# A change to a kernel

A Trainium2 kernel in raw Bass. Each change is traced through the code before it is run; then its result is given, and at the end why.

## The inputs

From the reference program:

~~~python
kernel_name = 'mk_decoder_postln_d1_seqx_r4_4b40fe'
~~~

The reference program's inputs, by name, type and shape:

~~~text
x: float32 [4, 1024, 256]
ctx_1024: float32 [4, 64, 256]
L0_attn_Wq: float32 [256, 256]
L0_attn_bq: float32 [256]
L0_attn_Wk: float32 [256, 256]
L0_attn_bk: float32 [256]
L0_attn_Wv: float32 [256, 256]
L0_attn_bv: float32 [256]
L0_attn_Wo: float32 [256, 256]
L0_attn_bo: float32 [256]
L0_xattn_Wq: float32 [256, 256]
L0_xattn_bq: float32 [256]
L0_xattn_Wkv: float32 [512, 256]
L0_xattn_bkv: float32 [512]
L0_xattn_Wo: float32 [256, 256]
L0_xattn_bo: float32 [256]
L0_ffn_ln1_w: float32 [256]
L0_ffn_ln1_b: float32 [256]
L0_ffn_w_qkv: float32 [256, 768]
L0_ffn_w_proj: float32 [256, 256]
L0_ffn_ln2_w: float32 [256]
L0_ffn_ln2_b: float32 [256]
L0_ffn_gate_w: float32 [256, 8]
L0_ffn_gate_b: float32 [8]
L0_ffn_w1: float32 [8, 256, 1024]
L0_ffn_w2: float32 [8, 1024, 256]
~~~

## The kernel

This version passes the check below. Parts that the changes do not touch are left out, as marked.

~~~python
from contextlib import ExitStack
import numpy as np
import concourse.bass as bass
from concourse import mybir
F32 = mybir.dt.float32
BF16 = mybir.dt.bfloat16
I32 = mybir.dt.int32
U32 = mybir.dt.uint32
ALU = mybir.AluOpType
ACT = mybir.ActivationFunctionType
AX = mybir.AxisListType
ds = bass.ds
B, S, D, H = 4, 1024, 256, 16
DK = D // H
P = 128
TPB = S // P
NT = B * TPB
# ... lines 18 to 23 left out
class Chain:
    def __init__(self, eng, sem, base=0):
        self.eng, self.sem, self.base, self.n = eng, sem, base, 0
    def link(self, ins):
        self.n += 1
        ins.then_inc(self.sem, 1)
        self.eng.wait_ge(self.sem, self.base + self.n)
def autocorrelation(nc, ctx, t, dram):
    def sb(name, shape, dt=F32):
        return ctx.enter_context(nc.sbuf_tensor("sb_" + name, shape, dt))
    def sem(name):
        return ctx.enter_context(nc.semaphore(name))
    X, ps = t["X"], t["ps"]
# ... lines 37 to 81 left out
    fold_steps, cross_steps, corr_steps, dve_steps, sort_steps = (sem("a_" + n) for n in (
# ... lines 83 to 85 left out
    with nc.Block() as block:
# ... lines 87 to 120 left out
        def _(pe):
# ... lines 122 to 134 left out
            def batch(b, last):
                pe.wait_ge(spectrum_T, 6 * (b + 1))
                for f in range(8):
                    r, q = f // 4, f % 4
                    if f < 4 and f % 2 == 0:
                        pe.wait_ge(corr_done, 2 + KT * b - 1 + f // 2)
                    elif f >= 4:
                        pe.wait_ge(qk_copied, 8 * b + f - 3)
                    for k in range(KT):
                        mm = pe.matmul(ps[4 + f % 4][:, :], xfT[:, k, r, q * P:(q + 1) * P], w_qk[:, k, :],
                                       start=(k == 0), stop=(k == KT - 1 and f != 3))
                    if f == 3:
                        mm = pe.matmul(ps[7][:, :], f0[:, :], b_qk[:, :], start=False, stop=True)
                    mm.then_inc(qk_done, 1)
                if not last:
                    forward(b + 1)
                pe.wait_ge(cross_done, b + 2)
                for c in range(KT):
                    cs = slice(c * P, (c + 1) * P)
                    for n, f in enumerate((0, 1, 4, 5)):
                        pe.matmul(ps[4 + 2 * c][:, :], cross[:, f, cs], inv_odd[:, n, :], start=(n == 0), stop=(n == 3))
                    for h in range(2):
                        for n in range(2):
                            mm = pe.matmul(ps[5 + 2 * c][:, h * 256:(h + 1) * 256], cross[:, 2 + h + 4 * n, cs],
                                           inv_even[:, 2 * h + n, :], start=(n == 0), stop=(n == 1))
                    mm.then_inc(inv_done, 1)
# ... lines 161 to 204 left out
        def _(act):
# ... lines 206 to 215 left out
            def batch(b, last):
                act.wait_ge(cross_done, b + 1)
                for f in range(8):
                    act.wait_ge(qk_done, 8 * b + f + 1)
                    act.activation(qk[:, f, :], ps[4 + f % 4][:, :], ACT.Identity).then_inc(qk_copied, 1)
                if not last:
                    turned(b + 1)
# ... lines 223 to 245 left out
        def _(dve):
# ... lines 247 to 255 left out
            def batch(b, last):
                if not last:
                    dve.wait_ge(spectrum, 4 * (b + 1))
                    folding(b + 1)
                dve.wait_ge(qk_copied, 8 * (b + 1))
                ch = Chain(dve, cross_steps, 4 * b)
                qr, kr, qi, ki = qk[:, 0:4, 0:D], qk[:, 0:4, D:2 * D], qk[:, 4:8, 0:D], qk[:, 4:8, D:2 * D]
                dve.tensor_tensor(cross[:, 4:8, :], qi, kr, ALU.mult)
                ch.link(dve.tensor_tensor(prod[:, :, :], qr, ki, ALU.mult))
                ch.link(dve.tensor_tensor(cross[:, 4:8, :], cross[:, 4:8, :], prod[:, :, :], ALU.subtract))
                dve.tensor_tensor(cross[:, 0:4, :], qr, kr, ALU.mult)
                ch.link(dve.tensor_tensor(prod[:, :, :], qi, ki, ALU.mult))
                ch.link(dve.tensor_tensor(cross[:, 0:4, :], cross[:, 0:4, :], prod[:, :, :], ALU.add))
                dve.tensor_copy(cross[0:1, 7, :], prod[0:1, 3, :])
                dve.tensor_tensor(cross[0:1, 3, :], qk[0:1, 3, 0:D], qk[0:1, 3, D:2 * D],
                                  ALU.mult).then_inc(cross_done, 1)
                ch = Chain(dve, corr_steps, 2 * KT * b)
                for c in range(KT):
                    dve.wait_ge(inv_done, KT * b + c + 1)
                    ch.link(dve.tensor_copy(prod[:, c, :], ps[5 + 2 * c][:, 256:512]))
                    dve.tensor_tensor(uv[:, c, 0, :], ps[5 + 2 * c][:, 0:256], prod[:, c, :], ALU.add)
                    ch.link(dve.tensor_tensor(uv[:, c, 1, :], prod[:, c, :], ps[5 + 2 * c][:, 0:256], ALU.subtract))
                    odd = ps[4 + 2 * c][:, :].rearrange("p (r n) -> p r n", r=2)
                    row = corr[:, ds(b * KT + c, 1), :].rearrange("p o (a r n) -> p (o a) r n", a=2, r=2)
                    dve.tensor_tensor(row[:, 0], uv[:, c, :, :], odd, ALU.add)
                    dve.tensor_tensor(row[:, 1], uv[:, c, :, :], odd, ALU.subtract).then_inc(corr_done, 1)
# ... lines 282 to 285 left out
            with dve.Fori(0, B - 1) as b:
                batch(b, False)
            batch(B - 1, True)
            ch = Chain(dve, dve_steps)
            dve.wait_ge(corr_done, 2 + G)
            for g in range(G):
                last = dve.max(m8[:, g, :], corr[:, g, :])
            ch.link(last)
            ch.link(dve.tensor_tensor(d8[:, :, :], m8[:, :, :], m8[:, :, 0:1].broadcast_to([P, G, TOP]), ALU.subtract))
            dve.sem_inc(diffs, 1)
            ch.link(dve.tensor_reduce(tail[:, 0:1], d8[:, :, TOP - 1], AX.X, ALU.max))
            dve.tensor_scalar(tail[:, 1:2], tail[:, 0:1], EXP_ZERO, None, ALU.is_ge).then_inc(tail_local, 1)
            dve.wait_ge(v_in, 80)
            for c in range(KT):
                dve.wait_ge(v_copied, c + 1)
                dve.tensor_tensor(
                    vblk[:, c, :, :].rearrange("p b (h i) -> p b h i", h=8),
                    vT[:, c, :].rearrange("p (b i) -> p b i", b=B).unsqueeze(2).broadcast_to([P, B, 8, DK]),
                    head_mask[:, :].unsqueeze(1).unsqueeze(3).broadcast_to([P, B, 8, DK]), ALU.mult).then_inc(vblk_done, 1)
# ... lines 305 to 307 left out
            ch.link(dve.tensor_reduce(wsum[:, :], e8[:, :, :], AX.X, ALU.add))
            ch.link(dve.reciprocal(wrec[:, :], wsum[:, :]))
            dve.wait_ge(zeroed, 2)
            ch.link(dve.tensor_tensor(w_sort[:, :, 0:TOP], e8[:, :, :],
                                      wrec[:, :].unsqueeze(2).broadcast_to([P, G, TOP]), ALU.mult))
# ... lines 313 to 315 left out
            with dve.If(general > 0):
                gs = Chain(dve, sort_steps)
                gs.link(dve.tensor_scalar(neg_m[:, :], m8[:, :, 0], -1.0, None, ALU.mult))
                STEPS = S // TOP
                for g in range(G):
                    with dve.Fori(0, STEPS) as i:
                        st = Chain(dve, sort_steps, 1 + g * STEPS * 2 + i * 2)
                        st.link(dve.max(cur8[:, :], corr[:, g, :]))
                        dve.tensor_copy(w_sort[:, g, ds(i * TOP, TOP)], cur8[:, :])
                        st.link(dve.match_replace(corr[:, g, :], cur8[:, :], corr[:, g, :], LOWEST))
                    dve.sem_inc(sorted_done, 1)
                for g in range(G):
                    dve.wait_ge(gen_exps, g + 1)
                    gs2 = Chain(dve, sort_steps, 1 + G * STEPS * 2 + g)
                    gs2.link(dve.reciprocal(wrec[:, g:g + 1], wsum[:, g:g + 1]))
                    dve.tensor_scalar(w_sort[:, g, :], w_sort[:, g, :], wrec[:, g:g + 1], None,
                                      ALU.mult).then_inc(gen_weights, 1)
                for b in range(B):
                    for i in range(1, TPB):
                        n = b * (TPB - 1) + i - 1
                        dve.wait_ge(gen_y, n + 1)
                        dve.tensor_tensor(X[:, b * TPB + i, :], X[:, b * TPB + i, :], ps[n % 4][:, 0:D],
                                          ALU.add).then_inc(gen_added, 1)
                dve.wait_ge(gen_added, B * (TPB - 1))
                dve.nop()
            dve.sem_inc(weights, 1)
            for b in range(B):
                dve.wait_ge(y_done, b + 1)
# ... lines 344 to 356 stand in the diff
def cross_attention(nc, ctx, t, dram):
    def sb(name, shape, dt=F32):
        return ctx.enter_context(nc.sbuf_tensor("sb_b_" + name, shape, dt))
    def sem(name):
        return ctx.enter_context(nc.semaphore("b_" + name))
    X, ps, pz, ident, neg_half = t["X"], t["ps"], t["pz"], t["ident"], t["neg_half"]
    C = dram["ctxT"].shape[1] // B
    HP = H // 2
# ... lines 365 to 375 left out
    ones_row = sb("ones_row", [1, P])
# ... lines 377 to 379 left out
    stats = sb("stats", [P, TPB, 6])
    mv = sb("mv", [P, TPB, 2])
    rstd = sb("rstd", [P, TPB])
    xs = sb("xs", [P, TPB, D])
# ... lines 384 to 391 left out
    w_in = sem("w_in")
    zeroed, k_done, k_copied, v_done = sem("zeroed"), sem("k_done"), sem("k_copied"), sem("v_done")
    kblk_done, vblk_done = sem("kblk_done"), sem("vblk_done")
    dve_steps = sem("dve_steps")
    spare = t["spare"]
    var_done, rstd_done, xs_done, xT_done, xT_copied, q_done, q_copied = (sem(n) for n in (
        "var_done", "rstd_done", "xs_done", "xT_done", "xT_copied", "q_done", "q_copied"))
    scores, shifted, probs, probsT, probsT_copied, pv, y_done, yT_done, yT_copied, out_done, res_done = (
        sem(n) for n in ("scores", "shifted", "probs", "probsT", "probsT_copied", "pv", "y_done", "yT_done",
                         "yT_copied", "out_done", "res_done"))
    loads = [
# ... lines 403 to 413 left out
    with nc.Block() as block:
        @block.sync
        def _(sp):
            for dst, src in loads:
                sp.dma_start(dst, src).then_inc(w_in, 16)
# ... lines 419 to 504 left out
        def _(act):
# ... lines 506 to 516 left out
            with act.Fori(0, B) as b:
# ... lines 518 to 526 left out
                for s in range(TPB + 2):
# ... lines 528 to 540 left out
                    if s < TPB:
                        act.wait_ge(shifted, n0 + s + 1)
                        act.activation(pr[:, s % 2, :, :], pr[:, s % 2, :, :], ACT.Exp,
                                       scale=float(DK) ** -0.5).then_inc(probs, 1)
        @block.vector
        def _(dve):
# ... lines 547 to 555 left out
            LINKS = 3 + 2 * TPB
            with dve.Fori(0, B) as b:
                n0 = b * TPB
                ch = Chain(dve, dve_steps, b * LINKS)
                tiles = X[:, ds(n0, TPB), :]
# ... lines 561 to 563 left out
                for n in range(TPB):
                    tp = dve.tensor_scalar(xs[:, n, :], tiles[:, n, :], mv[:, n, 0:1], rstd[:, n:n + 1],
                                           ALU.subtract, ALU.mult)
                tp.then_inc(xs_done, 1)
                for s in range(TPB + 2):
                    u, v = s - 1, s - 2
                    if s < TPB:
# ... lines 571 to 575 left out
                        dve.tensor_tensor(pr[:, s % 2, :, :], sc,
                                          mx[:, s % 2, :].unsqueeze(2).broadcast_to([P, H, C]), ALU.subtract).then_inc(shifted, 1)
                    if 0 <= u < TPB:
                        dve.wait_ge(pv, n0 + u + 1)
                        o = ps[6][:, 0:H * (DK + 1)].rearrange("p (h d) -> p h d", h=H)
                        ch.link(dve.reciprocal(rec[:, u % 2, :], o[:, :, DK]))
                        if u >= 2:
                            dve.wait_ge(yT_done, n0 + u - 1)
                        dve.tensor_tensor(y[:, u % 2, :].rearrange("p (h d) -> p h d", h=H), o[:, :, 0:DK],
                                          rec[:, u % 2, :].unsqueeze(2).broadcast_to([P, H, DK]), ALU.mult).then_inc(y_done, 1)
                    if 0 <= v < TPB:
                        dve.wait_ge(out_done, n0 + v + 1)
                        dve.tensor_tensor(tiles[:, v, :], xs[:, v, :], ps[7][:, D:2 * D], ALU.add).then_inc(res_done, 1)
                dve.wait_ge(res_done, 1 + n0 + TPB)
            assert ch.n == LINKS, ch.n
def project_qkv(nc, ctx, t, dram):
    def sb(name, shape, dt=F32):
        return ctx.enter_context(nc.sbuf_tensor("sb_c_" + name, shape, dt))
    def sem(name):
        return ctx.enter_context(nc.semaphore("c_" + name))
    X, ps, pz, ident, neg_half, v_all = t["X"], t["ps"], t["pz"], t["ident"], t["neg_half"], t["v_all"]
# ... lines 597 to 599 left out
    stats = sb("stats", [P, TPB, 6])
    mv = sb("mv", [P, TPB, 2])
    rstd = sb("rstd", [P, TPB])
    xs = sb("xs", [P, TPB, D])
    xT = sb("xT", [P, KT, S])
    parts = sb("parts", [P, 2, 3, S], BF16)
    rest = sb("rest", [P, 2, S])
    w_in, dve_steps = sem("w_in"), sem("dve_steps")
    spare = t["spare"]
    var_done, rstd_done, xs_done, xT_done, xT_copied = (sem(n) for n in (
        "var_done", "rstd_done", "xs_done", "xT_done", "xT_copied"))
    qk_done, high_done, rest_done, mid_done, low_done = (sem(n) for n in (
        "qk_done", "high_done", "rest_done", "mid_done", "low_done"))
    stored = [sem("stored0"), sem("stored1")]
    v_done, v_copied = sem("v_done"), sem("v_copied")
    U = 2 * KT
    loads = [(w[:, :, :], dram["w_qkv"].rearrange("(k p) n -> p k n", p=P)),
             (ln_w[:, :], dram["ln1_w"]), (ln_b[:, :], dram["ln1_b"])]
    with nc.Block() as block:
        @block.sync
        def _(sp):
            for q in stored:
                sp.sem_inc(q, 16)
            for dst, src in loads:
                sp.dma_start(dst, src).then_inc(w_in, 16)
            with sp.Fori(0, B) as b:
                for u in range(U):
                    dst = (dram["q_parts"], dram["k_parts"])[u // KT]
                    sp.wait_ge(high_done, U * b + u + 1)
                    sp.wait_ge(mid_done, U * b + u + 1)
                    sp.wait_ge(low_done, U * b + u + 1)
                    for i in range(3):
                        sp.dma_start(dst[i, ds(b * D + (u % KT) * P, P), :], parts[:, u % 2, i, :]).then_inc(stored[u % 2], 16)
            for q in stored:
# ... lines 634 to 651 stand in the diff
            with pe.Fori(0, B) as b:
                pe.wait_ge(xs_done, 2 * (b + 1))
                pe.wait_ge(v_copied, 1 + TPB // 2 * b)
                for n in range(TPB):
                    for k in range(KT):
                        tr = pe.transpose(ps[2 * (n // 4) + k][:, n % 4 * P:(n % 4 + 1) * P],
                                          xs[:, n, k * P:(k + 1) * P], ident[:, :])
                    if n % 4 == 3:
                        tr.then_inc(xT_done, 1)
                pe.wait_ge(xT_copied, 4 * (b + 1))
                for u in range(U):
                    if u >= 2:
                        pe.wait_ge(rest_done, 1 + U * b + u - 1)
                    else:
                        pe.wait_ge(rest_done, 1 + U * b)
# ... lines 667 to 670 left out
                    mm.then_inc(qk_done, 1)
                for n in range(TPB // 2):
                    for r in range(2):
                        i = 2 * n + r
                        for k in range(KT):
                            mm = pe.matmul(ps[n][:, r * D:(r + 1) * D], xT[:, k, i * P:(i + 1) * P],
                                           w[:, k, 2 * D:3 * D], start=(k == 0), stop=(k == KT - 1))
                    mm.then_inc(v_done, 1)
        @block.scalar
# ... lines 680 to 685 stand in the diff
                    for k in range(KT):
                        act.activation(xT[:, k, h * 512:(h + 1) * 512], ps[2 * h + k][:, :], ACT.Identity,
                                       bias=ln_b[:, k:k + 1], scale=ln_w[:, k:k + 1]).then_inc(xT_copied, 1)
                for u in range(U):
                    act.wait_ge(qk_done, U * b + u + 1)
# ... lines 691 to 696 stand in the diff
                                   ps[n][:, :].rearrange("p (r h d) -> p h r d", r=2, h=H), ACT.Identity).then_inc(v_copied, 1)
# ... lines 698 to 716 stand in the diff
                        dve.wait_ge(low_done, U * b + u - 1)
                    dve.scalar_tensor_tensor(out=rest[:, u % 2, :],
# ... lines 719 to 726 stand in the diff
    def sem(name):
        return ctx.enter_context(nc.semaphore("m_" + name))
    ps, ident, v_all, y_all = t["ps"], t["ident"], t["v_all"], t["y_all"]
    HEADS = B * H
    R = 6 * DK
    NB = 4
    q_s = sb("q", [R + 3, NB, S], BF16)
    k_s = sb("k", [R + 3, NB, S], BF16)
    v_s = sb("v", [P, 2, TPB, 32])
    pT = sb("pT", [P, 4, S])
    mx2 = sb("mx2", [P, 2, TPB, 2])
    neg_mx = sb("neg_mx", [P, 2, TPB])
    mxT = sb("mxT", [TPB, P])
    mx_rest = sb("mx_rest", [TPB, P])
    mx_parts = sb("mx_parts", [TPB, 2, 3, P], BF16)
    y_raw = sb("y_raw", [P, 256])
    rec = sb("rec", [P, 8])
    q_in = [sem(f"qk_in{i}") for i in range(NB)]
    max_in = [sem(f"max_in{i}") for i in range(NB)]
# ... lines 746 to 753 stand in the diff
            body(s, s, s // NB, 0)
        with eng.Fori(1, HEADS // NB) as it:
            for q in range(NB):
                body(it * NB + q, q, it, None)
        for s in range(HEADS, HEADS + 3):
            body(s, s % NB, s // NB, HEADS)
    def has(s, lag, edge):
        return edge is None or 0 <= s - lag < HEADS
    def turn(par, it, lag):
        return (par - lag) % NB, it + 1 - (1 if par < lag else 0)
    with nc.Block() as block:
        @block.sync
        def _(sp):
            def load(g, i):
                for dst, src, rows in ((q_s, "q_parts", ((0, 3), (0, 2), (0, 1))), (k_s, "k_parts", (0, 1, 2))):
                    at = 0
                    for n, r in zip((3, 2, 1), rows):
                        for j in range(n):
                            part = (r[0] + j) if src == "q_parts" else r
                            sp.dma_start(dst[at:at + DK, i, :], dram[src][part, ds(g * DK, DK), :]).then_inc(q_in[i], 16)
                            at += DK
            load(0, 0)
            def slot(s, par, it, edge):
                if has(s, -1, edge):
                    if not (edge == 0 and s + 1 < NB):
                        sp.wait_ge(scores2, 2 * TPB * (s + 2 - NB))
                    load(s + 1, (par + 1) % NB)
                if has(s, 1, edge):
                    i, _ = turn(par, it, 1)
                    sp.wait_ge(split_done, s)
                    for r in range(3):
                        sp.dma_start(q_s[R + r:R + r + 1, i, :].rearrange("o (t n) -> o t n", t=TPB),
                                     mx_parts[:, (par - 1) % 2, r, :]).then_inc(max_in[i], 16)
            for s in range(NB):
                slot(s, s, 0, 0)
            with sp.Fori(1, HEADS // NB - 1) as it:
                for q in range(NB):
                    slot(it * NB + q, q, it, None)
# ... lines 792 to 794 left out
        def _(pool):
            pool.memset(v_s[:, :, :, DK + 1:32], 0.0).then_inc(set_up, 1)
            pool.memset(v_s[:, :, :, DK:DK + 1], 1.0).then_inc(set_up, 1)
            pool.wait_ge(set_up, 3)
            def slot(s, par, it, edge):
                if has(s, 2, edge):
                    if not (edge == 0 and s - 4 < 0):
                        pool.wait_ge(pv, TPB * (s - 3))
# ... lines 803 to 808 stand in the diff
            pe.wait_ge(set_up, 3)
            def free_bank(read, g, par, j, edge):
                n = 2 * TPB * par + j
                if n == 0:
                    need = 2 * TPB * g
                elif n < 3:
                    need = 0
                else:
                    need = 2 * TPB * g + j - 2
                if not isinstance(need, int) or need > 0:
                    pe.wait_ge(read, need)
                return n % 3
            def sums(e, par2, m, edge_first):
                if m == 0 and not edge_first:
                    pe.wait_ge(y_copied, e)
                pe.wait_ge(exped, 2 * TPB * e + 2 * (m + 1))
# ... lines 825 to 828 left out
                mm.then_inc(pv, 1)
            def slot(s, par, it, edge):
                one, two, three = has(s, 0, edge), has(s, 2, edge), has(s, 3, edge)
                if one:
                    i, use = turn(par, it, 0)
                    pe.wait_ge(q_in[i], 12 * 16 * use)
                if two:
                    i2, use2 = turn(par, it, 2)
                for k in range(TPB):
                    if one:
                        for h in range(2):
                            j = 2 * k + h
                            bank = free_bank(maxed, s, par, j, edge)
                            pe.matmul(ps[bank][:, :], q_s[0:R, i, k * P:(k + 1) * P],
                                      k_s[0:R, i, h * 512:(h + 1) * 512], start=True, stop=True).then_inc(scores1, 1)
                    if two:
                        e = s - 2
                        if k == 0:
                            pe.wait_ge(max_in[i2], 48 * use2)
                            pe.wait_ge(v_in, e + 1)
                        for h in range(2):
                            j = 2 * k + h
                            bank = 3 + free_bank(exped, e, par, j, edge)
                            mm = pe.matmul(ps[bank][:, :], k_s[:, i2, k * P:(k + 1) * P],
                                           q_s[:, i2, h * 512:(h + 1) * 512], start=True, stop=True)
                            mm.then_inc(scores2, 1)
                    if k < 2:
                        if three:
                            sums(s - 3, (par - 3) % 2, TPB - 2 + k, False)
                    elif two:
                        sums(s - 2, par % 2, k - 2, edge == 0 and s == 2)
                    if k == 1 and has(s, 1, edge):
                        pe.wait_ge(neg_done, s)
                        if not (edge == 0 and s < 4):
                            pe.wait_ge(y_stored, s - 3)
                        pe.transpose(ps[7][0:TPB, 0:P], neg_mx[:, (par - 1) % 2, :], ident[:, :]).then_inc(mxT_done, 1)
                    if k == 4 and three:
                        pe.wait_ge(y_copied, s - 2)
                        if has(s, 1, edge):
                            pe.wait_ge(mxT_read, s)
                        else:
                            pe.wait_ge(y_stored, s - 3)
                        for r in range(2):
                            tr = pe.transpose(ps[7][:, r * P:(r + 1) * P], y_raw[:, r * P:(r + 1) * P], ident[:, :])
                        tr.then_inc(yT_done, 1)
            slots(pe, slot)
        @block.scalar
        def _(act):
            def slot(s, par, it, edge):
                two, three = has(s, 2, edge), has(s, 3, edge)
                for k in range(TPB):
                    if two:
                        e = s - 2
                        for h in range(2):
                            j = 2 * k + h
                            act.wait_ge(scores2, 2 * TPB * e + j + 1)
                            if h == 0 and not (edge == 0 and s == 2 and k < 4):
# ... lines 886 to 891 stand in the diff
                            act.wait_ge(yT_done, s - 3)
                        act.activation(y_raw[:, :], ps[6][:, 0:256], ACT.Identity).then_inc(y_copied, 1)
            slots(act, slot)
        @block.vector
        def _(dve):
# ... lines 897 to 934 stand in the diff
        return ctx.enter_context(nc.sbuf_tensor("sb_g_" + name, shape, dt))
    def sem(name):
        return ctx.enter_context(nc.semaphore("g_" + name))
    X, Z, ps, pz, ident, neg_half, y_all, logits = (t[n] for n in (
        "X", "Z", "ps", "pz", "ident", "neg_half", "y_all", "logits"))
    E = dram["gate_w"].shape[1]
    w = sb("w", [P, KT, D])
    w_gate = sb("w_gate", [P, KT, E])
    b_gate = sb("b_gate", [1, E])
    ln_w = sb("ln_w", [P, KT])
    ln_b = sb("ln_b", [P, KT])
    ones_row = sb("ones_row", [1, P])
    zeros = sb("zeros", [P, D])
    stats = sb("stats", [P, TPB, 6])
    mv = sb("mv", [P, TPB, 2])
    rstd = sb("rstd", [P, TPB])
# ... lines 951 to 953 left out
    zs = sb("zs", [P, TPB, D])
    zT = sb("zT", [P, KT, S])
    w_in, dve_steps, ready, cleared = sem("w_in"), sem("dve_steps"), sem("ready"), sem("cleared")
    ys_done, yT_done, yT_copied, out_done, res_done = (sem(n) for n in (
        "ys_done", "yT_done", "yT_copied", "out_done", "res_done"))
    spare, x3_added = t["spare"], sem("x3_added")
    var_done, rstd_done, zs_done, z_kept, zT_done, zT_copied, logits_done, logits_copied = (sem(n) for n in (
        "var_done", "rstd_done", "zs_done", "z_kept", "zT_done", "zT_copied", "logits_done", "logits_copied"))
    loads = [(w[:, :, :], dram["w_proj"].rearrange("(k p) n -> p k n", p=P)),
             (w_gate[:, :, :], dram["gate_w"].rearrange("(k p) n -> p k n", p=P)),
             (b_gate[:, :], dram["gate_b"]), (ln_w[:, :], dram["ln2_w"]), (ln_b[:, :], dram["ln2_b"])]
    with nc.Block() as block:
        @block.sync
        def _(sp):
            for dst, src in loads:
                sp.dma_start(dst, src).then_inc(w_in, 16)
            sp.wait_ge(ready, 2)
            sp.dma_start(dram["sorted"].rearrange("(j p) d -> p j d", p=P),
                         zeros[:, :].unsqueeze(1).broadcast_to([P, dram["sorted"].shape[0] // P, D])).then_inc(cleared, 16)
# ... lines 973 to 1000 stand in the diff
                                          ys[:, n, k * P:(k + 1) * P], ident[:, :])
# ... lines 1002 to 1015 stand in the diff
                                          zs[:, n, k * P:(k + 1) * P], ident[:, :])
                    if n % 4 == 3:
# ... lines 1018 to 1066 stand in the diff
    def sem(name):
        return ctx.enter_context(nc.semaphore("r_" + name))
    ps, logits, dest, owner, Z = (t[n] for n in ("ps", "logits", "dest", "owner", "Z"))
    E = dram["gate_w"].shape[1]
    J = dram["sorted"].shape[0] // P
    before = sb("before", [P, P])
    every = sb("every", [P, P])
    prefer = sb("prefer", [P, E])
    starts = sb("starts", [P, NT])
# ... lines 1076 to 1090 left out
    w_in, ones_set, hot_done, counted, steps, dest_done, scattered = (sem(n) for n in (
        "w_in", "ones_set", "hot_done", "counted", "steps", "dest_done", "scattered"))
    loads = [(before[:, :], dram["before"]), (prefer[:, :], dram["prefer"]), (starts[:, :], dram["starts"]),
             (block_no[:, :], dram["block_no"])]
    with nc.Block() as block:
        @block.sync
        def _(sp):
            for dst, src in loads:
                sp.dma_start(dst, src).then_inc(w_in, 16)
        @block.gpsimd
        def _(pool):
            pool.memset(every[:, :], 1.0).then_inc(ones_set, 1)
            pool.wait_ge(dest_done, 1)
            for n in range(NT):
                pool.indirect_dma_start(dram["sorted"], bass.IndirectOffsetOnAxis(ap=dest[:, n:n + 1], axis=0),
                                        Z[:, n, :], None).then_inc(scattered, 16)
            pool.wait_ge(scattered, 16 * NT)
        @block.tensor
        def _(pe):
            pe.wait_ge(w_in, 16 * len(loads))
# ... lines 1111 to 1116 left out
        def _(dve):
            dve.wait_ge(w_in, 16 * len(loads))
            ch = Chain(dve, steps)
            def over_e(ap):
                return ap.unsqueeze(2).broadcast_to([P, NT, E])
            ch.link(dve.tensor_reduce(best[:, :], logits[:, :, :], AX.X, ALU.max))
            ch.link(dve.tensor_tensor(hot[:, :, :], logits[:, :, :], over_e(best[:, :]), ALU.is_equal))
# ... lines 1124 to 1153 left out
def experts(nc, ctx, t, dram):
    def sb(name, shape, dt=F32):
        return ctx.enter_context(nc.sbuf_tensor("sb_e_" + name, shape, dt))
    def sem(name):
        return ctx.enter_context(nc.semaphore("e_" + name))
    ps, pz, ident, owner = (t[n] for n in ("ps", "pz", "ident", "owner"))
    E, _, HID = dram["w1"].shape
    HT = HID // P
    J = dram["sorted"].shape[0] // P
    W = 3
# ... lines 1164 to 1175 left out
    stored = [sem(f"stored{i}") for i in range(W)]
    xT_done, xT_copied, h_done, h_copied, y_done, y_copied = (sem(n) for n in (
# ... lines 1178 to 1180 left out
    with nc.Block() as block:
# ... lines 1182 to 1212 left out
        def _(pe):
            def turn(j, it, q):
                pe.wait_ge(rows_in[q], 16 * (it + 1))
                pe.wait_ge(xT_copied, 2 * j)
                for k in range(KT):
                    tr = pe.transpose(ps[7][:, k * P:(k + 1) * P], x_in[:, q, k * P:(k + 1) * P], ident[:, :])
                tr.then_inc(xT_done, 1)
# ... lines 1220 to 1286 left out
def finish(nc, ctx, t, dram, out):
    def sb(name, shape, dt=F32):
        return ctx.enter_context(nc.sbuf_tensor("sb_f_" + name, shape, dt))
    def sem(name):
        return ctx.enter_context(nc.semaphore("f_" + name))
    X, dest, Y, neg_half = (t[n] for n in ("X", "dest", "Z", "neg_half"))
    stats = sb("stats", [P, TPB, 6])
    mv = sb("mv", [P, TPB, 2])
    rstd = sb("rstd", [P, TPB])
    gathered = [sem(f"gathered{b}") for b in range(B)]
    spare = t["spare"]
    summed, dve_steps, var_done, rstd_done, normed, stored = (sem(n) for n in (
        "summed", "dve_steps", "var_done", "rstd_done", "normed", "stored"))
    with nc.Block() as block:
# ... lines 1301 to 1312 left out
        def _(dve):
            ch = Chain(dve, dve_steps)
            for b in range(B):
                dve.wait_ge(gathered[b], 16 * TPB)
                tiles = X[:, b * TPB:(b + 1) * TPB, :]
# ... lines 1318 to 1321 left out
                for n in range(TPB):
                    tp = dve.tensor_scalar(tiles[:, n, :], tiles[:, n, :], mv[:, n, 0:1], rstd[:, n:n + 1],
# ... lines 1324 to 1331 left out
def decoder(nc, dram, out):
    E = dram["gate_w"].shape[1]
# ... lines 1334 to 1338 left out
    with ExitStack() as ctx:
        def sb(name, shape, dt=F32):
            return ctx.enter_context(nc.sbuf_tensor(name, shape, dt))
        t = {}
        pz = ctx.enter_context(nc.psum_tensor("banks", [P, 8, 512], F32))
        t["pz"], t["ps"] = pz, [pz[:, i, :] for i in range(8)]
        t["X"] = sb("X", [P, NT, D])
        t["ident"] = sb("ident_sb", [P, P])
        t["neg_half"] = sb("neg_half", [P, TPB])
        t["spare"] = ctx.enter_context(nc.semaphore("spare"))
# ... lines 1349 to 1360 left out
        with ExitStack() as attention:
            t["y_all"] = attention.enter_context(nc.sbuf_tensor("y_all", [P, B * H, TPB, DK], F32))
            with ExitStack() as own:
                t["v_all"] = own.enter_context(nc.sbuf_tensor("v_all", [P, B * H, TPB, DK], F32))
# ... lines 1365 to 1368 left out
            t["Z"] = attention.enter_context(nc.sbuf_tensor("Z", [P, NT, D], F32))
            t["logits"] = attention.enter_context(nc.sbuf_tensor("logits", [P, NT, E], F32))
            t["dest"] = attention.enter_context(nc.sbuf_tensor("dest", [P, NT], U32))
            t["owner"] = attention.enter_context(nc.sbuf_tensor("owner", [1, J], I32))
# ... lines 1373 to 1395 left out
def kernel(**inputs):
# ... lines 1397 to 1403 left out
    E = f["L0_ffn_gate_w"].shape[1]
# ... lines 1405 to 1442 left out
~~~

## The check

Each version is built for the chip and then run in the instruction-level simulator with its race detector on. The run must end, and the outputs must be finite and agree with the reference within bounds. A version can fail by a data race, a semaphore race, a deadlock, NaN or inf, wrong values, a read of memory that it has not written, or a refusal by the build. The simulator fills memory that was never written with NaN and refuses most reads of bytes that still belong to an earlier tile.

## Change 1, to the kernel above

~~~diff
--- before.py
+++ after.py
@@ -344,13 +344,13 @@
                 dve.tensor_tensor(X[:, b * TPB, :], X[:, b * TPB, :], ps[4 + b][:, 0:D], ALU.add)
 def alone(eng, spare):
     eng.sem_inc(spare, 1)
-def layer_stats(dve, ch, tiles, stats, mv, spare):
+def layer_stats(dve, ch, tiles, stats, mv, spare, count=TPB):
     alone(dve, spare)
-    for n in range(TPB):
+    for n in range(count):
         last = dve.bn_stats(stats[:, n, :], tiles[:, n, :])
     ch.link(last)
     alone(dve, spare)
-    for n in range(TPB):
+    for n in range(count):
         last = dve.bn_aggr(mv[:, n, :], stats[:, n, :])
     ch.link(last)
     ch.link(dve.tensor_scalar(mv[:, :, 1], mv[:, :, 1], EPS, None, ALU.add))
@@ -634,18 +634,21 @@
                 sp.wait_ge(q, 16 + 3 * 16 * B * U // 2)
         @block.gpsimd
         def _(pool):
-            with pool.Fori(0, B) as b:
-                for r in range(2):
-                    pool.wait_ge(var_done, 2 * b + r + 1)
-                    pool.tensor_tensor(rstd[:, :], mv[:, :, 1], neg_half[:, :], ALU.pow).then_inc(rstd_done, 1)
+            def scale(b, r):
+                pool.wait_ge(var_done, 2 * b + r + 1)
+                pool.tensor_tensor(rstd[:, :], mv[:, :, 1], neg_half[:, :], ALU.pow).then_inc(rstd_done, 1)
+            def units(b, last):
                 for u in range(U):
-                    pool.wait_ge(rest_done, 1 + U * b + u + 1)
-                    pool.wait_ge(stored[u % 2], 16 + 48 * (U // 2 * b + u // 2))
-                    alone(pool, spare)
-                    pool.tensor_copy(parts[:, u % 2, 1, :], rest[:, u % 2, :]).then_inc(mid_done, 1)
+                    if u % 2 == 0 and not last:
+                        scale(b + 1, u // 2)
                     pool.wait_ge(mid_done, U * b + u + 1)
                     pool.tensor_tensor(parts[:, u % 2, 2, :], rest[:, u % 2, :], parts[:, u % 2, 1, :],
                                        ALU.subtract).then_inc(low_done, 1)
+            scale(0, 0)
+            scale(0, 1)
+            with pool.Fori(0, B - 1) as b:
+                units(b, False)
+            units(B - 1, True)
         @block.tensor
         def _(pe):
             pe.wait_ge(w_in, 16 * len(loads))
@@ -680,6 +683,9 @@
         def _(act):
             act.sem_inc(v_copied, 1)
             act.wait_ge(w_in, 16 * len(loads))
+            def middle(b, u):
+                act.wait_ge(rest_done, 1 + U * b + u + 1)
+                act.activation(parts[:, u % 2, 1, :], rest[:, u % 2, :], ACT.Identity).then_inc(mid_done, 1)
             with act.Fori(0, B) as b:
                 for h in range(2):
                     act.wait_ge(xT_done, 2 * b + h + 1)
@@ -691,6 +697,9 @@
                     act.wait_ge(stored[u % 2], 16 + 48 * (U // 2 * b + u // 2))
                     act.activation(parts[:, u % 2, 0, :], pz[:, 4 + 2 * (u % 2):6 + 2 * (u % 2), :].rearrange("p q n -> p (q n)"),
                                    ACT.Identity, scale=float(DK) ** -0.5 if u < KT else 1.0).then_inc(high_done, 1)
+                    if u >= 1:
+                        middle(b, u - 1)
+                middle(b, U - 1)
                 for n in range(TPB // 2):
                     act.wait_ge(v_done, TPB // 2 * b + n + 1)
                     act.activation(v_all[:, ds(b * H, H), 2 * n:2 * n + 2, :],
@@ -698,19 +707,18 @@
         @block.vector
         def _(dve):
             dve.sem_inc(rest_done, 1)
-            LINKS = 6
-            with dve.Fori(0, B) as b:
-                ch = Chain(dve, dve_steps, b * LINKS)
+            def norm(b, r):
+                ch = Chain(dve, dve_steps, 6 * b + 3 * r)
                 tiles = X[:, ds(b * TPB, TPB), :]
-                for r in range(2):
-                    layer_stats(dve, ch, tiles, stats, mv, spare)
-                    dve.sem_inc(var_done, 1)
-                    dve.wait_ge(rstd_done, 2 * b + r + 1)
-                    for n in range(TPB):
-                        tp = dve.tensor_scalar((tiles, xs)[r][:, n, :], tiles[:, n, :], mv[:, n, 0:1], rstd[:, n:n + 1],
-                                               ALU.subtract, ALU.mult)
-                    tp.then_inc(xs_done, 1)
-                    dve.wait_ge(xs_done, 2 * b + r + 1)
+                layer_stats(dve, ch, tiles, stats, mv, spare)
+                dve.sem_inc(var_done, 1)
+                dve.wait_ge(rstd_done, 2 * b + r + 1)
+                for n in range(TPB):
+                    tp = dve.tensor_scalar((tiles, xs)[r][:, n, :], tiles[:, n, :], mv[:, n, 0:1], rstd[:, n:n + 1],
+                                           ALU.subtract, ALU.mult)
+                tp.then_inc(xs_done, 1)
+                dve.wait_ge(xs_done, 2 * b + r + 1)
+            def units(b, last):
                 for u in range(U):
                     dve.wait_ge(high_done, U * b + u + 1)
                     if u >= 2:
@@ -719,8 +727,14 @@
                                              in0=pz[:, 4 + 2 * (u % 2):6 + 2 * (u % 2), :].rearrange("p q n -> p (q n)"),
                                              scalar=float(DK) ** -0.5 if u < KT else 1.0, in1=parts[:, u % 2, 0, :],
                                              op0=ALU.mult, op1=ALU.subtract).then_inc(rest_done, 1)
+                    if u % 2 == 0 and not last:
+                        norm(b + 1, u // 2)
                 dve.wait_ge(low_done, U * (b + 1))
-            assert ch.n == LINKS, ch.n
+            norm(0, 0)
+            norm(0, 1)
+            with dve.Fori(0, B - 1) as b:
+                units(b, False)
+            units(B - 1, True)
 def self_attention(nc, ctx, t, dram):
     def sb(name, shape, dt=F32):
         return ctx.enter_context(nc.sbuf_tensor("sb_m_" + name, shape, dt))
@@ -746,8 +760,8 @@
     set_up, v_in, scores1, maxed, neg_done, mxT_done, mxT_read, split_done = (sem(n) for n in (
         "set_up", "v_in", "scores1", "maxed", "neg_done", "mxT_done", "mxT_read", "split_done"))
     y_rec, spare = sem("y_rec"), t["spare"]
-    scores2, exped, pv, y_copied, yT_done, y_stored, dve_steps = (sem(n) for n in (
-        "scores2", "exped", "pv", "y_copied", "yT_done", "y_stored", "dve_steps"))
+    scores2, exped, pv, y_copied, yT_done, y_stored, pool_steps = (sem(n) for n in (
+        "scores2", "exped", "pv", "y_copied", "yT_done", "y_stored", "pool_steps"))
     LINKS1 = 3
     def slots(eng, body):
         for s in range(NB):
@@ -803,6 +817,19 @@
                     alone(pool, spare)
                     pool.tensor_copy(v_s[:, par % 2, :, 0:DK],
                                      v_all[:, ds(s - 2, 1), :, :].rearrange("p o n d -> p (o n) d")).then_inc(v_in, 1)
+                if has(s, 1, edge):
+                    c = Chain(pool, pool_steps, (s - 1) * LINKS1)
+                    mp = mx_parts[:, (par - 1) % 2, :, :]
+                    i, use = turn(par, it, 3)
+                    if not (edge == 0 and s < 3):
+                        pool.wait_ge(max_in[i], 48 * use)
+                    pool.wait_ge(mxT_read, s)
+                    alone(pool, spare)
+                    c.link(pool.tensor_copy(mp[:, 0, :], mxT[:, :]))
+                    c.link(pool.tensor_tensor(mx_rest[:, :], mxT[:, :], mp[:, 0, :], ALU.subtract))
+                    alone(pool, spare)
+                    c.link(pool.tensor_copy(mp[:, 1, :], mx_rest[:, :]))
+                    pool.tensor_tensor(mp[:, 2, :], mx_rest[:, :], mp[:, 1, :], ALU.subtract).then_inc(split_done, 1)
             slots(pool, slot)
         @block.tensor
         def _(pe):
@@ -886,6 +913,11 @@
                                 act.wait_ge(pv, TPB * e + k - 3)
                             act.activation(pT[:, k % 4, h * 512:(h + 1) * 512], ps[3 + (2 * TPB * par + j) % 3][:, :],
                                            ACT.Exp).then_inc(exped, 1)
+                    if k == 2 and has(s, 1, edge):
+                        act.wait_ge(mxT_done, s)
+                        if not (edge == 0 and s < 2):
+                            act.wait_ge(split_done, s - 1)
+                        act.activation(mxT[:, :], ps[7][0:TPB, 0:P], ACT.Identity).then_inc(mxT_read, 1)
                     if k == 1 and three:
                         act.wait_ge(pv, TPB * (s - 2))
                         if not (edge == 0 and s == 3):
@@ -897,38 +929,25 @@
             dve.memset(k_s[R:R + 3, :, :], 1.0).then_inc(set_up, 1)
             def slot(s, par, it, edge):
                 one, three = has(s, 0, edge), has(s, 3, edge)
-                for k in range(TPB):
+                for j in range(2 * TPB):
                     if one:
-                        for h in range(2):
-                            j = 2 * k + h
-                            dve.wait_ge(scores1, 2 * TPB * s + j + 1)
-                            dve.tensor_reduce(mx2[:, par % 2, k, h:h + 1], ps[(2 * TPB * par + j) % 3][:, :], AX.X, ALU.max).then_inc(maxed, 1)
-                    if k == 1 and has(s, 1, edge):
-                        c = Chain(dve, dve_steps, (s - 1) * LINKS1)
-                        mp = mx_parts[:, (par - 1) % 2, :, :]
-                        i, use = turn(par, it, 3)
-                        dve.wait_ge(mxT_done, s)
-                        dve.tensor_copy(mxT[:, :], ps[7][0:TPB, 0:P]).then_inc(mxT_read, 1)
-                        if not (edge == 0 and s < 3):
-                            dve.wait_ge(max_in[i], 48 * use)
-                        dve.wait_ge(mxT_read, s)
-                        c.link(dve.tensor_copy(mp[:, 0, :], mxT[:, :]))
-                        c.link(dve.tensor_tensor(mx_rest[:, :], mxT[:, :], mp[:, 0, :], ALU.subtract))
-                        c.link(dve.tensor_copy(mp[:, 1, :], mx_rest[:, :]))
-                        dve.tensor_tensor(mp[:, 2, :], mx_rest[:, :], mp[:, 1, :], ALU.subtract).then_inc(split_done, 1)
-                    if k == 4 and three:
+                        dve.wait_ge(scores1, 2 * TPB * s + j + 1)
+                        dve.tensor_reduce(mx2[:, par % 2, j // 2, j % 2:j % 2 + 1], ps[(2 * TPB * par + j) % 3][:, :],
+                                          AX.X, ALU.max).then_inc(maxed, 1)
+                    if j == 0 and has(s, 1, edge):
+                        dve.wait_ge(maxed, 2 * TPB * s)
+                        dve.tensor_reduce(neg_mx[:, (par - 1) % 2, :], mx2[:, (par - 1) % 2, :, :], AX.X, ALU.max,
+                                          negate=True).then_inc(neg_done, 1)
+                    yt = ps[7][:, 0:256].rearrange("p (r j d) -> p j r d", r=2, j=4)
+                    if j == 10 and three:
                         dve.wait_ge(yT_done, s - 2)
-                        yt = ps[7][:, 0:256].rearrange("p (r j d) -> p j r d", r=2, j=4)
                         dve.reciprocal(rec[:, :].rearrange("p (j r) -> p j r", j=4), yt[:, :, :, DK]).then_inc(y_rec, 1)
+                    if j == 11 and three:
                         dve.wait_ge(y_rec, s - 2)
                         dve.tensor_tensor(
                             y_all[:, ds(s - 3, 1), :, :].rearrange("p o (j r) d -> p (o j) r d", j=4), yt[:, :, :, 0:DK],
                             rec[:, :].rearrange("p (j r) -> p j r", j=4).unsqueeze(3).broadcast_to([P, 4, 2, DK]),
                             ALU.mult).then_inc(y_stored, 1)
-                if one:
-                    dve.wait_ge(maxed, 2 * TPB * (s + 1))
-                    dve.tensor_reduce(neg_mx[:, par % 2, :], mx2[:, par % 2, :, :], AX.X, ALU.max,
-                                      negate=True).then_inc(neg_done, 1)
             slots(dve, slot)
 def gate(nc, ctx, t, dram):
     def sb(name, shape, dt=F32):
@@ -973,28 +992,36 @@
             sp.wait_ge(cleared, 16)
         @block.gpsimd
         def _(pool):
-            pool.sem_inc(z_kept, 1)
             pool.memset(ones_row[:, :], 1.0).then_inc(ready, 1)
             pool.memset(zeros[:, :], 0.0).then_inc(ready, 1)
             pool.wait_ge(ready, 2)
-            with pool.Fori(0, B) as b:
+            pool.sem_inc(x3_added, 1)
+            def gather_heads(b):
                 pool.wait_ge(yT_done, 1 + 2 * b)
                 alone(pool, spare)
                 pool.tensor_copy(ys[:, :, :].rearrange("p n (h d) -> p h n d", h=H), y_all[:, ds(b * H, H), :, :]).then_inc(ys_done, 1)
+            def batch(b, more):
                 pool.wait_ge(var_done, b + 1)
                 pool.tensor_tensor(rstd[:, :], mv[:, :, 1], neg_half[:, :], ALU.pow).then_inc(rstd_done, 1)
+                if more:
+                    gather_heads(b + 2)
                 pool.wait_ge(zs_done, b + 1)
                 alone(pool, spare)
-                pool.tensor_copy(Z[:, ds(b * TPB, TPB), :], zs[:, :, :]).then_inc(z_kept, 1)
                 pool.tensor_tensor(X[:, ds(b * TPB, TPB), :], X[:, ds(b * TPB, TPB), :], x3[:, :, :], ALU.add).then_inc(x3_added, 1)
+            gather_heads(0)
+            gather_heads(1)
+            with pool.Fori(0, B - 2) as b:
+                batch(b, True)
+            batch(B - 2, False)
+            batch(B - 1, False)
         @block.tensor
         def _(pe):
             pe.sem_inc(yT_done, 1)
-            pe.wait_ge(w_in, 16 * len(loads))
-            pe.wait_ge(ready, 2)
-            with pe.Fori(0, B) as b:
+            pe.sem_inc(zT_done, 1)
+            def project(b):
                 pe.wait_ge(ys_done, b + 1)
-                pe.wait_ge(zT_copied, 1 + 4 * b)
+                if not isinstance(b, int):
+                    pe.wait_ge(logits_copied, b)
                 for n in range(TPB):
                     for k in range(KT):
                         tr = pe.transpose(ps[2 * (n // 4) + k][:, n % 4 * P:(n % 4 + 1) * P],
@@ -1002,14 +1029,17 @@
                     if n % 4 == 3:
                         tr.then_inc(yT_done, 1)
                 pe.wait_ge(yT_copied, 2 * (b + 1))
-                pe.wait_ge(logits_copied, 1 + b)
                 for n in range(TPB):
+                    if n == 0:
+                        pe.wait_ge(res_done, 1 + TPB // 2 * b)
                     for k in range(KT):
                         mm = pe.matmul(ps[4 + n // 2][:, n % 2 * D:(n % 2 + 1) * D], yT[:, k, n * P:(n + 1) * P],
                                        w[:, k, :], start=(k == 0), stop=(k == KT - 1))
                     if n % 2 == 1:
                         mm.then_inc(out_done, 1)
+            def score(b):
                 pe.wait_ge(zs_done, b + 1)
+                pe.wait_ge(logits_copied, 1 + b)
                 for n in range(TPB):
                     for k in range(KT):
                         tr = pe.transpose(ps[2 * (n // 4) + k][:, n % 4 * P:(n % 4 + 1) * P],
@@ -1018,49 +1048,66 @@
                         tr.then_inc(zT_done, 1)
                 pe.wait_ge(zT_copied, 1 + 4 * (b + 1))
                 for n in range(TPB):
-                    pe.matmul(ps[4][:, n * E:(n + 1) * E], ones_row[:, :], b_gate[:, :], start=True, stop=False)
+                    pe.matmul(ps[0][:, n * E:(n + 1) * E], ones_row[:, :], b_gate[:, :], start=True, stop=False)
                     for k in range(KT):
-                        mm = pe.matmul(ps[4][:, n * E:(n + 1) * E], zT[:, k, n * P:(n + 1) * P], w_gate[:, k, :],
+                        mm = pe.matmul(ps[0][:, n * E:(n + 1) * E], zT[:, k, n * P:(n + 1) * P], w_gate[:, k, :],
                                        start=False, stop=(k == KT - 1))
                 mm.then_inc(logits_done, 1)
+            pe.wait_ge(w_in, 16 * len(loads))
+            pe.wait_ge(ready, 2)
+            project(0)
+            with pe.Fori(0, B - 1) as b:
+                project(b + 1)
+                score(b)
+            score(B - 1)
         @block.scalar
         def _(act):
-            act.sem_inc(logits_copied, 1)
-            act.sem_inc(zT_copied, 1)
-            act.wait_ge(w_in, 16 * len(loads))
-            with act.Fori(0, B) as b:
+            def first(b):
                 for h in range(2):
                     act.wait_ge(yT_done, 1 + 2 * b + h + 1)
                     act.activation(yT[:, :, h * 512:(h + 1) * 512], pz[:, 2 * h:2 * h + 2, :], ACT.Identity).then_inc(yT_copied, 1)
+            def second(b):
+                act.wait_ge(zs_done, b + 1)
+                act.activation(Z[:, ds(b * TPB, TPB), :], zs[:, :, :], ACT.Identity).then_inc(z_kept, 1)
                 for h in range(2):
-                    act.wait_ge(zT_done, 2 * b + h + 1)
+                    act.wait_ge(zT_done, 1 + 2 * b + h + 1)
                     for k in range(KT):
                         act.activation(zT[:, k, h * 512:(h + 1) * 512], ps[2 * h + k][:, :], ACT.Identity,
                                        bias=ln_b[:, k:k + 1], scale=ln_w[:, k:k + 1]).then_inc(zT_copied, 1)
                 act.wait_ge(logits_done, b + 1)
-                act.activation(logits[:, ds(b * TPB, TPB), :], ps[4][:, 0:TPB * E].rearrange("p (n e) -> p n e", n=TPB),
+                act.activation(logits[:, ds(b * TPB, TPB), :], ps[0][:, 0:TPB * E].rearrange("p (n e) -> p n e", n=TPB),
                                ACT.Identity).then_inc(logits_copied, 1)
+            act.wait_ge(w_in, 16 * len(loads))
+            act.sem_inc(zT_copied, 1)
+            act.sem_inc(logits_copied, 1)
+            act.sem_inc(z_kept, 1)
+            first(0)
+            with act.Fori(0, B - 1) as b:
+                first(b + 1)
+                second(b)
+            second(B - 1)
         @block.vector
         def _(dve):
-            LINKS = 3
+            dve.sem_inc(res_done, 1)
             with dve.Fori(0, B) as b:
-                ch = Chain(dve, dve_steps, b * LINKS)
+                ch = Chain(dve, dve_steps, b * 3)
                 tiles = X[:, ds(b * TPB, TPB), :]
                 for n in range(TPB // 2):
                     dve.wait_ge(out_done, TPB // 2 * b + n + 1)
+                    if n == 0:
+                        dve.wait_ge(x3_added, 1 + b)
                     dve.tensor_tensor(x3[:, 2 * n:2 * n + 2, :], tiles[:, 2 * n:2 * n + 2, :],
                                       ps[4 + n][:, :].rearrange("p (r d) -> p r d", r=2), ALU.add).then_inc(res_done, 1)
-                dve.wait_ge(res_done, TPB // 2 * (b + 1))
+                dve.wait_ge(res_done, 1 + TPB // 2 * (b + 1))
                 layer_stats(dve, ch, x3, stats, mv, spare)
                 dve.sem_inc(var_done, 1)
                 dve.wait_ge(rstd_done, b + 1)
                 dve.wait_ge(z_kept, 1 + b)
+                dve.wait_ge(zT_done, 1 + 2 * b)
                 for n in range(TPB):
                     tp = dve.tensor_scalar(zs[:, n, :], x3[:, n, :], mv[:, n, 0:1], rstd[:, n:n + 1],
                                            ALU.subtract, ALU.mult)
                 tp.then_inc(zs_done, 1)
-                dve.wait_ge(x3_added, b + 1)
-            assert ch.n == LINKS, ch.n
 def route(nc, ctx, t, dram):
     def sb(name, shape, dt=F32):
         return ctx.enter_context(nc.sbuf_tensor("sb_r_" + name, shape, dt))
~~~

### Trace

1. Hunks, in order.
- `layer_stats` gains `count=TPB`; no printed caller passes it.
- project_qkv, Pool: the middle copy leaves, `scale(b+1, ·)` enters at units 0 and 2.
- project_qkv, ACT: `middle` writes `parts[:, u%2, 1]` one unit late.
- project_qkv, DVE: `norm(b+1, ·)` runs inside units 0 and 2 of batch b (X, xs, mv, rstd).
- self_attention: `dve_steps` becomes `pool_steps`; the three-way split moves to Pool, the `mxT` copy to ACT, the `neg_mx` reduce to j == 0 of the next slot, y work to j 10 and 11.
- gate: project/score skewed on PE, first/second on ACT, gathers ahead on Pool, the Z copy on ACT, logits in ps[0], new initial increments on x3_added, zT_done and res_done.

2. project_qkv, parts and rest. Does ACT overwrite parts[.,1] while a DMA still reads it? `middle(b, u-1)` comes after ACT's own wait `stored[u % 2] >= 16 + 48 * (U // 2 * b + u // 2)` issued for unit u-1. For b=1, u=2 that is 16+48*3=160: three earlier uses of slot 0, each sent after low_done. Both the DMA and Pool's read are behind it. Pool reads rest without waiting on rest_done, but `mid_done` comes from an ACT instruction that waited for `rest_done >= 1+U*b+u+1`. rest is rewritten after `low_done >= U*b+u-1`, and for units 0 and 1 after the batch-end wait `low_done >= U*(b+1)`. Ordered.

3. xs and X. norm(b+1,1) writes xs during unit 2 of batch b. Before it DVE waits `high_done >= U*b+3`, which follows qk_done, and PE's matmuls come after the transposes that read xs. The Trainium skill's TensorE page says matmuls complete in program order, so the transposes are over. norm(b+1,0) changes X rows of batch b+1 in place; no one else in the printed code reads them there. mv is read by Pool before rstd_done, rstd by DVE before xs_done. Links: bases 0,3,6,9,..., three links each, matching 6*b+3*r.

4. Can the interleave stall? Batch 0: DVE rest(0), then norm(1,0) raises var_done to 3. Pool, having done scale(0,1), waits for exactly 3, scales, then needs mid_done 1. ACT does high(1), which needs qk_done 2, and PE needs only rest_done 1. Then middle(0). DVE unit 2 needs low_done 1 and high_done 3; ACT high(2) needs stored[0]=64, fed by unit 0. norm(1,1) raises var_done to 4; Pool reaches scale(1,1) after low(1), which needs middle(1) after high(2). No cycle. Batch 2 repeats it with norm(3,·), and batch 3 has no norm and no scale. var_done totals 8.

5. self_attention: `neg_mx`. DVE no longer waits on mxT_done. Is head s-3's transpose finished reading when slot s rewrites the same parity? With s=5: DVE has waited scores1 >= 81, a matmul of slot 5; the transpose of head 2 stood in PE's slot 3, so in-order completion covers it. At s=HEADS there is no scores1 wait in that slot, but slot HEADS-1 waited for the last one. mx2 is read after `maxed >= 2*TPB*s`; only DVE increments it, in order, so the pending j=0 increment cannot stand in for an earlier one. The next overwrite of that parity is in slot s+1, behind DVE's wait for that slot's `scores1`, whose matmul PE issues only after waiting for a `maxed` count that DVE raises after the `neg_mx` reduce.

6. Bank 7. The old DVE copy preceded the next neg_done; now ACT reads the bank. Can PE's slot 2 transpose hit ACT's read of head 0? For slot 2, `two` holds, and at k == 0 PE waits `max_in[i2] >= 48`, whose DMAs followed split_done 1, which followed mxT_read 1. Closed, and generally slot s implies mxT_read s-1. The yT transposes at k == 4 wait for mxT_read s. DVE's yT read ends at y_stored s-2, which PE wants before slot s+1's transpose. Slots HEADS+1 and HEADS+2 take the y_stored branch.

7. The split on Pool. `mxT`: ACT waits `split_done >= s-1` for s >= 2, so Pool's reads of the previous head are over. `mx_parts[(s-1)%2]` was last sent for head s-3; turn(par,it,3) names its queue, use count included. RAW steps are linked three times, base (s-1)*3. mx_rest's last reader is the Pool instruction that raises split_done to s-1; ACT waits for that count before mxT_read s, and Pool waits for mxT_read s before it rewrites mx_rest. Operands lie in SBUF, so the no-PSUM rule is kept; ACT does the PSUM read.

8. Progress in slot s=6. PE k=1 needs neg_done 6, which DVE issues after scores1 97. ACT k=2 takes mxT, needing split_done 5. Pool slot 5 needs max_in of head 2, sent in SP slot 3. PE k=4 needs mxT_read 6 and y_copied 4 (ACT k=1). DVE at j=10 has already reduced j=10, so PE is past k=4 and yT_done 4 arrives. Each wait looks backwards.

9. gate, PSUM. project(j) writes banks 0-3 after `logits_copied >= j`; with the initial 1, j=2 means batch 0's logits and zT reads are over. For j=1 there are none, and yT reads of batch 0 ended at yT_copied 2. score(b) follows `yT_copied >= 2*(b+2)` from project(b+1), plus logits_copied 1+b. Logits go into ps[0] after `zT_copied >= 1+4*(b+1)`, all four ACT reads of that batch. Each group's `start=True` clears bits only after the previous group in the bank is complete. Banks 4-7 are rewritten after `res_done >= 1+4*b`.

10. gate, SBUF. ys: gather 1 waits yT_done 3, gather 2 waits 5, both halves of the preceding transposes. yT and zT are rewritten after later PE instructions signal. zs: DVE waits z_kept 1+b and zT_done 1+2*b, covering ACT's Z copy and PE's reads. x3: `x3_added >= 1+b` covers Pool's add of b-1; Pool adds after zs_done, so DVE's X reads of that batch are done. Z and zs carry F32, legal for ACT.

11. gate, cycle check at b=1. PE project(2) needs ys_done 3 (gather 2 in Pool batch 0, needing transposes of 1, done in iteration 0), logits_copied 2 (ACT second(0), score(0) earlier) and res_done 9. The last needs out_done of batch 1 and x3_added 2, hence zs(0), which needs only initial counts. zs(1) needs score(0)'s transposes and second(0), both before. Pool's loop gathers 2 and 3, then two batches without; the last score(3) needs zs(3), which needs score(2). It ends.

12. Weighing. No fault was met. The riskiest new access is ACT's read of ps[7] for mxT in early slots, where neg_done no longer orders it against PE; `pe.wait_ge(max_in[i2], 48 * use2)` at k == 0 closes it. What remains is the unseen part, such as the allocation lines in gate and how the builder lowers `b + 1` expressions. The forecast is that the version passes.

Verdict before the run: it passes the check (chance of passing: 85 in 100).

### Result

The version passed the check.

## Why change 1 passed

A near version failed with a data race:

~~~text
PsumBankConflict: PSUM bank conflict (core 0): Activation READ(banks) and the earlier PE WRITE(banks) both use PSUM bank 0, partitions 0-31, and nothing orders them: the earlier instruction is PE instruction #5800 and engine Activation is only synchronized with PE instructions through #5793.
Prior Instruction I-5381 :  PE Matmult out=[dt.float32@banks_set+384:[[4096, 128], [1, 128]]] in=[dt.float32@ident_sb_set:[[128, 128], [1, 128]], dt.float32@sb_g_zs_set+768:[[2048, 128], [1, 128]]] start_tensor_calc=True stop_tensor_calc=True is_transpose=True tile_size=(128, 128) tile_position=(0, 0) 
[cut]
~~~

From that version to this one:

~~~diff
--- before.py
+++ after.py
@@ -1040,4 +1040,5 @@
             def score(b):
                 pe.wait_ge(zs_done, b + 1)
+                pe.wait_ge(logits_copied, 1 + b)
                 for n in range(TPB):
                     for k in range(KT):
~~~

The most fragile place is PSUM bank 0 in gate. The logits now accumulate in `ps[0]`, and `score` also transposes zs into banks 0-3. The earlier kernel kept logits in `ps[4]` and held that bank with `pe.wait_ge(logits_copied, 1 + b)` before the projection.

Inside the new loop, `project(b + 1)` already waits for logits_copied >= b + 1, so `score(b)` is covered for b = 0, 1, 2. After the loop `score(B - 1)` directly follows `score(B - 2)`, with no project between. Its `pe.wait_ge(zs_done, b + 1)` says nothing about ACT's copy of batch 2's logits. The line in `score` asks for logits_copied >= 4: the initial 1 plus the copies of batches 0, 1 and 2.

The near version lacks that line. Its message names a zs transpose at `banks_set+384`, tile n = 3, k = 0 of bank 0, against an Activation read synchronized through PE #5793. If #5793 is batch 2's last logits matmul, the seventh transpose after it is #5800, which fits; the read is likely that logits copy. The PSUM skill page gives the rule: two engines on one bank and quadrant must be ordered, or they collide.

On a chip. No chip run of this version is shown, and a pass in the simulator leaves that open.

The trace in hindsight. The forecast was right. Step 9 decided it, citing "plus logits_copied 1+b", but did not see that this wait is indispensable for the last call.

Step 9 is false for b = 3: "follows `yT_copied >= 2*(b+2)` from project(b+1)". There is no project(4); project(3) gave yT_copied >= 8, not 10, and logits_copied >= 3, one short of the 4 needed.

Step 11, "needs only initial counts", is false: zs(0) also waits for rstd_done >= 1, which Pool supplies after var_done 1; no cycle follows.

Step 12 ranked ps[7] riskiest, where the near failure lay in bank 0. Steps 3 and 12 leaned on left-out lines. The pass settles the doubts about allocation and the lowering of `b + 1` for the simulator.

To carry over. When a loop is skewed so that one stage runs ahead and the last call is peeled, check each PSUM bank wait for the peeled call alone, since a wait inherited from the other stage is absent there.
